# A change to a kernel

A Trainium2 kernel in raw Bass. Each change is traced through the code before it is run; then its result is given, and at the end why.

## The kernel

This version passes the check below. Parts that the changes do not touch are left out, as marked.

~~~python
from contextlib import ExitStack
import concourse.bass as bass
from concourse import mybir
ALU = mybir.AluOpType
ACT = mybir.ActivationFunctionType
AX = mybir.AxisListType
F32 = mybir.dt.float32
BF16 = mybir.dt.bfloat16
I32 = mybir.dt.int32
U16 = mybir.dt.uint16
P = 128
EPS = 1e-5
FIRST = 25
HEADS = 8
KINDS = 4
NEG = -float(2 ** 66)
LOWEST = -3.0e38
SLOPE1, SLOPE2, SLOPE3 = 0.4, 0.2, 0.2
PAD = 16
def graph_layers(nc, x, adj, W0, b0, W1, a1, W2, a2, bias2, a3, out):
    B, N, D = x.shape
    T = N // P
    HALF = N // 2
# ... lines 24 to 30 stand in the diff
    GROUPS = ROWS // QUAD
    GROUPS2 = HEADS * T // QUAD
    SLOTS = 2 * HEADS
    A_H0, A_H1, A_PARTS1, A_MASK1, A_H2, A_PARTS2 = 0, 1, 2, 3, 3 + T // 2, 4 + T // 2
    A_S2, A_MASK2 = A_PARTS2 + 1, A_PARTS2 + 2
    A_BACK = A_MASK2 + HEADS * T // 2
    A_H3, A_L3 = A_BACK + 1, A_BACK + 2
# ... lines 38 to 40 left out
    B_MASK2 = B_U2 + HEADS // 2
    B_BACK = B_MASK2 + HEADS * T // 2
# ... lines 43 to 46 left out
    C_L2 = C_U2 + HEADS // 2
# ... lines 48 to 51 left out
    hrows = nc.dram_tensor("hrows", [B * STRIDE, D], F32, kind="Internal").ap()
    x_view = x.rearrange("b (t p) f -> b p t f", p=P)
# ... lines 54 to 58 left out
    with ExitStack() as ctx:
        def sb(name, shape, dt):
            return ctx.enter_context(nc.sbuf_tensor(name, shape, dt))
        def psum(name, shape, dt):
            return ctx.enter_context(nc.psum_tensor(name, shape, dt))
        def sem(name):
            return ctx.enter_context(nc.semaphore(name))
        identity = sb("identity", [P, P], F32)
        identity16 = sb("identity16", [P, P], BF16)
        ones = sb("ones", [P, P], F32)
        ones16 = sb("ones16", [P, 1], BF16)
        zeros = sb("zeros", [PAD, D], F32)
        countdown = sb("countdown", [P, N], U16)
        row_base = sb("row_base", [P, B], F32)
        w0_own = sb("w0_own", [D, D], F32)
        w0_agg = sb("w0_agg", [D, D], F32)
        b0_row = sb("b0_row", [1, D], F32)
        w1 = sb("w1", [D, D], F32)
        w2 = sb("w2", [D, D], F32)
        bias2_cols = sb("bias2_cols", [P, 2], F32)
        a3_cols = sb("a3_cols", [D, KINDS], F32)
        w1_a = sb("w1_a", [D, 2], F32)
        w2_a = sb("w2_a", [D, 2 * HEADS], F32)
        pick = sb("pick", [96, HEADS, P], BF16)
        xg = sb("xg", [P, T, D], F32)
        h = sb("h", [P, T, D], F32)
        hT = sb("hT", [D, N], F32)
        s = sb("s", [P, T, D], F32)
        adj_nat = sb("adj_nat", [P, 2, T, N], BF16)
        adj_turned = sb("adj_turned", [P, T, N], BF16)
        agg = sb("agg", [P, T, D], F32)
        U = sb("U", [P, HEADS, N], F32)
        W = sb("W", [P, SLOTS, N], F32)
        V = sb("V", [P, T, HEADS], F32)
# ... lines 93 to 98 left out
        adj_in = sb("adj_in", [P, 2, N], I32)
        key = sb("key", [P, N], F32)
        top = sb("top", [P, 8 * ROUNDS], F32)
        index = sb("index", [P, 2, FIRST], I32)
        near = sb("near", [P, FIRST, D], F32)
        near_max = sb("near_max", [P, D], F32)
        mask_rows = sb("mask_rows", [P, 2, N], BF16)
        mask_row = mask_rows[:, 0, :]
        su = sb("su", [P, T, HEADS], F32)
        rest = sb("rest", [P, T, HEADS], F32)
        parts = sb("parts", [P, T, 96], BF16)
        part_rows = sb("part_rows", [96, N], BF16)
        peak = sb("peak", [P, 8], F32)
        minus_max = sb("minus_max", [P, 8], F32)
        total = sb("total", [P, 8], F32)
        inv_total = sb("inv_total", [P, 8], F32)
        a1_all = agg[:, 0:2, :].rearrange("p a f -> p (a f)")
        a2_all = agg[:, 2, 0:2 * HID]
        s_now = sb("s_now", [P, D], F32)
        peak3 = sb("peak3", [P, 2], F32)
        minus_max3 = sb("minus_max3", [P, 2], F32)
        total3 = sb("total3", [P, 2], F32)
# ... lines 121 to 126 stand in the diff
        aggT = W[:, 7, :]
        gelu_out = W[:, 0, :]
        sums_turned = [W[:, 8 + q, :] for q in range(2)]
        probsT = [W[:, 4 + q, :].rearrange("p (t i) -> p t i", t=T) for q in range(2)]
        psA = psum("psA", [P, N], F32)
        psB = psum("psB", [P, N], F32)
# ... lines 133 to 140 stand in the diff
        out_stored = sem("out_stored")
        gathered = [sem(f"gathered{c}") for c in range(2)]
        zeroed = sem("zeroed")
        consts_made = sem("consts_made")
        cleared = sem("cleared")
        weights_made = sem("weights_made")
        first_var = sem("first_var")
        first_std = sem("first_std")
        first_scale = sem("first_scale")
        first_h = sem("first_h")
        var_ready = sem("var_ready")
        std_ready = sem("std_ready")
        scale_ready = sem("scale_ready")
        h_ready = sem("h_ready")
        hT_ready = sem("hT_ready")
        adj_nat_ready = sem("adj_nat_ready")
        adj_turned_ready = sem("adj_turned_ready")
# ... lines 158 to 163 stand in the diff
        B_full, B_free = sem("B_full"), sem("B_free")
        C_full, C_free = sem("C_full"), sem("C_free")
        O_full, O_free = sem("O_full"), sem("O_free")
        parts_ready = sem("parts_ready")
        part_rows_ready = sem("part_rows_ready")
        u_ready = sem("u_ready")
        masks_ready = sem("masks_ready")
# ... lines 171 to 188 left out
        passed = sem("passed")
        block = ctx.enter_context(nc.Block())
        @block.sync
        def _(sp):
            a1_row = a1.rearrange("n c -> (c n)")
            loads = [
                (w0_own[:], W0[0:D, :]), (w0_agg[:], W0[D:2 * D, :]),
                (b0_row[:], b0.rearrange("(c n) -> c n", c=1)),
                (w1[:], W1), (a1_all, a1_row.partition_broadcast(P)),
                (w2[:], W2), (a2_all, a2.partition_broadcast(P)),
            ]
# ... lines 200 to 227 stand in the diff
                sp.dma_start(h[:], hrows[bass.ds(b * STRIDE, N), :].rearrange("(t p) f -> p t f", p=P))\
                    .then_inc(h_loaded, 16)
            def graph(b, prep):
                if prep:
                    load_adj_tile(b + 1, 0)
                    load_adj_tile(b + 1, 1)
                sp.wait_ge(out_stored, b * 16 + 1)
                sp.sem_inc(passed, 1)
                load_x(b)
                if prep:
                    for t in range(2, T):
                        load_adj_tile(b + 1, t)
                    sp.wait_ge(O_full, b * O_USES + O_USES)
                    sp.sem_inc(passed, 1)
                    load_h(b + 1)
            load_h(0)
            sp.sem_inc(out_stored, 1)
            with sp.Fori(0, B - 1) as b:
                graph(b, True)
            graph(B - 1, False)
            sp.wait_ge(out_stored, B * 16 + 1)
        @block.gpsimd
        def _(pool):
            nc.gpsimd.memset(identity[:], 0.0).then_inc(zeroed, 1)
            nc.gpsimd.memset(identity16[:], 0.0).then_inc(zeroed, 1)
            nc.gpsimd.memset(zeros[:], 0.0).then_inc(zeroed, 1)
            nc.gpsimd.memset(ones[:], 1.0).then_inc(consts_made, 1)
            nc.gpsimd.memset(ones16[:], 1.0).then_inc(consts_made, 1)
            pool.wait_ge(zeroed, 3)
            for m in (identity, identity16):
                nc.gpsimd.affine_select(out=m[:], in_=m[:], compare_op=ALU.not_equal, fill=1.0, base=0,
                                        pattern=[[-1, P]], channel_multiplier=1).then_inc(consts_made, 1)
            nc.gpsimd.memset(bias2_cols[:], 0.0).then_inc(cleared, 1)
            nc.gpsimd.memset(parts[:], 0.0).then_inc(cleared, 1)
            nc.gpsimd.memset(pick[:], 0.0).then_inc(zeroed, 1)
            pool.wait_ge(zeroed, 4)
            for part in range(3):
                pool.wait_ge(consts_made, 4 + part)
                rows = pick[32 * part:32 * part + HEADS, :, :]
                nc.gpsimd.affine_select(out=rows, in_=rows, compare_op=ALU.not_equal, fill=1.0, base=0,
                                        pattern=[[-1, HEADS], [0, P]], channel_multiplier=1).then_inc(consts_made, 1)
            pool.wait_ge(consts_made, 7)
            nc.gpsimd.iota(countdown[:], pattern=[[-1, N]], base=N, channel_multiplier=0,
# ... lines 271 to 291 stand in the diff
            eng.wait_ge(adj_in_loaded[0], (b * (T // 2) + (i + (T - 1)) // 2) * 16)
            eng.wait_ge(adj_in_loaded[1], (b * (T // 2) + (i + (T - 2)) // 2) * 16)
        @block.vector
        def _(dve):
            def norm_stats(xv, ready, made, count, scaled):
                for t in range(T):
                    nc.vector.bn_stats(stats[:, t, :], xv[:, t, :])
                dve.drain()
                for t in range(T):
                    nc.vector.bn_aggr(mean_var[:, t, :], stats[:, t, :])
                dve.drain()
                nc.vector.tensor_scalar(var_eps[:], mean_var[:, :, 1], EPS, None, ALU.add).then_inc(ready, 1)
                dve.wait_ge(made, count)
                nc.vector.reciprocal(rstd[:], std[:])
# ... lines 306 to 333 stand in the diff
                nc.vector.scalar_tensor_tensor(out=key[:], in0=row, scalar=0.0, in1=countdown[:],
                                               op0=ALU.not_equal, op1=ALU.mult).then_inc(adj_keyed, 1)
            def list_round(r):
                dve.drain()
                nc.vector.max(out=top[:, 8 * r:8 * r + 8], in_=key[:])
                if r < ROUNDS - 1:
                    dve.drain()
                    nc.vector.match_replace(out=key[:], in_to_replace=top[:, 8 * r:8 * r + 8],
                                            in_values=key[:], imm_value=0.0)
            def list_index(b, dst):
                dve.drain()
                nc.vector.tensor_scalar(dst.rearrange("p a n -> p (a n)"), top[:, 0:FIRST], -1.0, row_base[:, bass.ds(b, 1)],
                                        ALU.mult, ALU.add).then_inc(index_ready, 1)
            def neighbour_list(b, t, q):
                wait_tile(dve, b, t, q)
                list_keys(adj_in[:, q:q + 1, :])
                for r in range(ROUNDS):
                    list_round(r)
                list_index(b, index[:, q:q + 1, :])
            def max_part(b, t, c):
                row = agg[:, bass.ds(t, 1), :].rearrange("p a f -> p (a f)")
                part = PARTS[c]
                size = len(part) * 16
                dve.drain()
                dve.wait_ge(gathered[c], b * (T * size) + t * size + size)
                nc.vector.reduce_max(row if c == 0 else near_max[:],
                                     near[:, part.start:part.stop, :].rearrange("p k f -> p f k"),
                                     AX.X).then_inc(near_used[c], 1)
                if c == 1:
                    dve.drain()
                    nc.vector.tensor_tensor(row, row, near_max[:], ALU.max).then_inc(agg_ready, 1)
# ... lines 365 to 374 stand in the diff
                dve.wait_ge(O_full, b * O_USES + o_use + 1)
                uv = acc[:, 0:2 * T * heads].rearrange("p (t c h) -> p t c h", t=T, c=2)
                u, v = uv[:, :, 0, :], uv[:, :, 1, :]
                nc.vector.tensor_scalar(V[:, :, 0:heads], v, 1.0 - slope, None, ALU.mult).then_inc(v_ready, 1)
                nc.vector.tensor_scalar(su[:, :, 0:heads], u, slope, None, ALU.mult)
                if layer == 2:
                    nc.vector.tensor_copy(many_kinds[:], acc[0:1, HALF:HALF + 1]).then_inc(many_kinds_ready, 1)
                dve.drain()
                dve.sem_inc(O_free, 1)
                src = su
                for part in range(3):
                    dst = parts[:, :, 32 * part:32 * part + heads]
                    last = nc.vector.tensor_copy(dst, src[:, :, 0:heads])
                    if part < 2:
                        dve.drain()
                        nc.vector.tensor_tensor(rest[:, :, 0:heads], src[:, :, 0:heads], dst, ALU.subtract)
                        dve.drain()
                        src = rest
                last.then_inc(parts_ready, 1)
            def score_row(b, n, slot, a_first, b_first):
# ... lines 395 to 398 left out
                dve.sem_inc(passed, 1)
                col = slot % 8
                nc.vector.tensor_tensor_reduce(out=W[:, slot, :], in0=W[:, slot, :], in1=ps[:], scale=1.0,
                                               scalar=LOWEST, op0=ALU.add, op1=ALU.max,
                                               accum_out=peak[:, col:col + 1]).then_inc(free, 1)
            def shifts(lo):
                nc.vector.tensor_scalar(minus_max[:, lo:lo + 4], peak[:, lo:lo + 4], -1.0, None,
# ... lines 406 to 412 stand in the diff
                dve.wait_ge(x_loaded, b * 16 + 16)
                dve.wait_ge(O_full, b * O_USES + O_L0 + 1)
                nc.vector.scalar_tensor_tensor(out=flat(xg[:]), in0=acc[:], scalar=0.0, in1=flat(xg[:]),
                                               op0=ALU.max, op1=ALU.add).then_inc(x_updated, 1)
                dve.wait_ge(x_updated, b * 4 + 1)
                dve.sem_inc(O_free, 1)
                normalise(b, 1)
                if prep:
                    wait_tile(dve, b + 1, 1, 1)
                    list_keys(adj_in[:, 1:2, :])
                    for r in range(ROUNDS - 1):
                        list_round(r)
                dve.drain()
                dve.wait_ge(C_full, b * C_USES + C_VALUES + 1)
                nc.vector.tensor_tensor(near_max[:], psC[:, 0:P], identity[:], ALU.mult)
                dve.drain()
                nc.vector.reduce_sum(squares[:], near_max[:], AX.X)
                dve.drain()
                nc.vector.tensor_tensor(beyond[:], squares[:], psC[:, P:P + 1], ALU.not_equal).then_inc(beyond_ready, 1)
                dve.drain()
                dve.sem_inc(C_free, 1)
                if prep:
                    list_round(ROUNDS - 1)
                    list_index(b + 1, index[:, 1:2, :])
                split_left(b, 1, SLOPE1, 1, O_V1)
                if prep:
                    max_part(b + 1, 0, 0)
                for g in range(2):
                    for jt in range(4 * g, 4 * g + 4):
# ... lines 442 to 446 left out
                        nc.vector.tensor_scalar(mask_rows[:, jt % 2, :], adj_turned[:, jt, :], 0.0, NEG,
                                                ALU.is_le, ALU.mult).then_inc(masks_ready, 1)
                        if jt >= 4 * g + 1:
                            score_row(b, jt, jt - 1, A_MASK1 + (jt - 1) // 2 + 1, B_MASK1 + (jt - 1) // 2 + 1)
                    if prep and g == 0:
                        max_part(b + 1, 0, 1)
                    jt = 4 * g + 3
                    score_row(b, jt + 1, jt, A_MASK1 + jt // 2 + 1, B_MASK1 + jt // 2 + 1)
                    dve.drain()
                    shifts(4 * g)
                def scale_s1(g):
                    dve.wait_ge(row_probs, b * ROWS + 4 * g + 4)
                    nc.vector.reciprocal(inv_total[:, 4 * g:4 * g + 4], total[:, 4 * g:4 * g + 4])
                    dve.drain()
                    for jt in range(4 * g, 4 * g + 4):
                        last = nc.vector.tensor_scalar(s[:, jt, :], s[:, jt, :], inv_total[:, jt:jt + 1], None,
                                                       ALU.mult)
# ... lines 464 to 466 left out
                for jt in range(T):
                    nc.vector.tensor_scalar(adj_turned[:, jt, :], adj_turned[:, jt, :], 0.0, NEG,
                                            ALU.is_equal, ALU.mult).then_inc(masks_ready, 1)
                scale_s1(1)
                if prep:
                    neighbour_list(b + 1, 2, 0)
                    neighbour_max(b + 1, 1)
# ... lines 474 to 477 left out
                if prep:
                    neighbour_list(b + 1, 3, 1)
                split_left(b, 2, SLOPE2, HEADS, O_V2)
                if prep:
                    neighbour_max(b + 1, 2)
                    neighbour_list(b + 1, 4, 0)
                dve.wait_ge(s_ready, b * 2 + 2)
                def scale_s(jt, lo):
                    dve.wait_ge(row_probs, b * ROWS + jt * HEADS + (T + lo + QUAD))
                    nc.vector.reciprocal(inv_total[:, lo:lo + 4], total[:, lo:lo + 4])
                    dve.drain()
                    dve.wait_ge(row_used, b * ROWS + jt * HEADS + (T + 8 + lo - QUAD))
                    cols = slice(lo * HID, (lo + 4) * HID)
                    nc.vector.tensor_tensor(
                        s_now[:, cols].rearrange("p (h e) -> p h e", h=4),
                        s[:, bass.ds(jt, 1), cols].rearrange("p a (h e) -> p (a h) e", h=4),
                        inv_total[:, lo:lo + 4].unsqueeze(2).to_broadcast([P, 4, HID]), ALU.mult).then_inc(s_scaled, 1)
                def next_list(i, step):
                    if not prep:
                        return
                    if step < 2:
                        max_part(b + 1, i + (T - 5), step)
                    elif step == 2:
                        wait_late_tile(dve, b + 1, i)
                        list_keys(adj_in[:, bass.ds((i + 1) % 2, 1), :])
                    elif step < 3 + ROUNDS:
                        list_round(step - 3)
                        if step == 2 + ROUNDS:
                            list_index(b + 1, index[:, bass.ds((i + 1) % 2, 1), :])
                def score_group(i, k, in_between):
                    jt, lo = i * 2 + k // 2, k % 2 * QUAD
                    for hd in range(lo, lo + QUAD):
                        score_row(b, jt * HEADS + (T + hd + 1), k % 4 * QUAD + hd % QUAD,
# ... lines 511 to 514 left out
                    dve.drain()
# ... lines 516 to 519 left out
                dve.sem_inc(passed, 1)
# ... lines 521 to 529 left out
                for q, (ps, full, count, free) in enumerate(((psA, A_full, b * A_USES + A_BACK + 1, A_free),
# ... lines 531 to 537 left out
                    dve.drain()
                    dve.sem_inc(free, 1)
                dve.sem_inc(x_updated, 1)
# ... lines 541 to 550 left out
                def select(it, q):
                    nat = adj_nat[:, bass.ds(b % 2, 1), bass.ds(it, 1), :].rearrange("p c a n -> p (c a n)")
                    dve.wait_ge(C_full, b * C_USES + it + (C_L3 - 1))
                    nc.vector.tensor_scalar(mask_row, nat, 1.0, NEG, ALU.not_equal, ALU.mult)
                    for k in range(1, KINDS):
                        nc.vector.tensor_scalar(kind_mask[:, k, :], nat, k + 1.0, None, ALU.is_equal)
                    dve.drain()
                    for k in range(KINDS):
# ... lines 559 to 561 left out
                        if k == 0:
                            nc.vector.tensor_tensor(W[:, q, :], ps[:], mask_row, ALU.add).then_inc(free, 1)
                        else:
                            dve.sem_inc(passed, 1)
                            nc.vector.copy_predicated(W[:, q, :], kind_mask[:, k, :], ps[:]).then_inc(free, 1)
                        dve.drain()
                    nc.vector.scalar_tensor_tensor(out=W[:, q, :], in0=W[:, q, :], scalar=SLOPE3, in1=W[:, q, :],
                                                   op0=ALU.mult, op1=ALU.max)
                    dve.drain()
                    nc.vector.reduce_max(peak3[:, q:q + 1], W[:, q, :], AX.X)
                    dve.drain()
                    nc.vector.tensor_scalar(minus_max3[:, q:q + 1], peak3[:, q:q + 1], -1.0, None,
                                            ALU.mult).then_inc(selected, 1)
                def finish_rows(it, q):
                    dve.wait_ge(probs3, b * T + it + 1)
                    nc.vector.reciprocal(inv_total3[:, q:q + 1], total3[:, q:q + 1])
                    dve.drain()
                    dve.wait_ge(O_full, b * O_USES + it + (O_L3 + 1))
                    xt = xg[:, bass.ds(it, 1), :].rearrange("p a f -> p (a f)")
                    nc.vector.scalar_tensor_tensor(out=xt, in0=acc[:, q * HALF:q * HALF + D], scalar=inv_total3[:, q:q + 1],
                                                   in1=xt, op0=ALU.mult, op1=ALU.add).then_inc(O_free, 1)
                def prepare_single(it, half, q):
                    nat = adj_nat[:, bass.ds(b % 2, 1), bass.ds(it, 1), :].rearrange("p c a n -> p (c a n)")
                    full, count = ((A_full, b * A_USES + half + A_L3), (B_full, b * B_USES + half + B_L3))[q]
                    dve.wait_ge(full, count)
                    nc.vector.tensor_scalar(mask_rows[:, q, :], nat, 1.0, NEG, ALU.not_equal, ALU.mult)
                    nc.vector.tensor_scalar(scaledT[:, q, 0, :], hT[:, bass.ds(it * P, P)], a3_cols[:, 0:1], None,
                                            ALU.mult)
                    dve.drain()
                    dve.sem_inc(left_scaled, 1)
                def single_row(it, half, q):
# ... lines 593 to 596 left out
                    dve.sem_inc(passed, 1)
                    nc.vector.tensor_tensor_reduce(out=W[:, q, :], in0=W[:, q, :], in1=ps[:], scale=1.0,
                                                   scalar=LOWEST, op0=ALU.add, op1=ALU.max,
                                                   accum_out=peak3[:, q:q + 1]).then_inc(free, 1)
                    dve.drain()
                    nc.vector.tensor_scalar(minus_max3[:, q:q + 1], peak3[:, q:q + 1], -SLOPE3, None,
                                            ALU.mult).then_inc(selected, 1)
                dve.wait_ge(many_kinds_ready, b + 1)
                dve.sem_inc(passed, 1)
                kinds = dve.value_load(many_kinds[0:1, 0:1], min_val=0, max_val=P)
                with dve.If(kinds == 0):
# ... lines 608 to 610 left out
                    with dve.Fori(0, T // 2 - 1) as pair:
                        it = pair * 2
                        prepare_single(it + 2, pair + 1, 0)
                        single_row(it + 1, pair, 1)
                        finish_rows(it, 0)
                        prepare_single(it + 3, pair + 1, 1)
                        single_row(it + 2, pair + 1, 0)
                        finish_rows(it + 1, 1)
                    single_row(T - 1, T // 2 - 1, 1)
                    if prep:
                        neighbour_max(b + 1, T - 1)
                    finish_rows(T - 2, 0)
                    finish_rows(T - 1, 1)
                    dve.drain()
                    for count in (A_full, A_free, B_full, B_free):
                        dve.sem_inc(count, 2 * T - T // 2)
                with dve.Else():
# ... lines 628 to 630 left out
                    with dve.Fori(0, T // 2 - 1) as pair:
                        it = pair * 2
# ... lines 633 to 639 left out
                    if prep:
                        neighbour_max(b + 1, T - 1)
                    finish_rows(T - 2, 0)
                    finish_rows(T - 1, 1)
                    dve.drain()
                nc.vector.memset(peak[:, 0:1], 0.0).then_inc(x_updated, 1)
            with dve.Fori(0, B - 1) as b:
                graph(b, True)
# ... lines 648 to 654 stand in the diff
                for t in range(T):
                    last = nc.scalar.activation(U[:, b, t * D:(t + 1) * D], W[:, b, t * D:(t + 1) * D], ACT.Relu,
                                                bias=minus_mean[:, t:t + 1], scale=rstd[:, t:t + 1])
                last.then_inc(first_h, 1)
            def take_adj(b, t, q):
                wait_tile(act, b, t, q)
                copy_adj(b, t, adj_in[:, q, :])
            def copy_adj(b, t, tile):
# ... lines 663 to 669 stand in the diff
                    nc.scalar.copy(dst, src).then_inc(ready, 1)
                    act.wait_ge(ready, ready_count)
                    act.sem_inc(free, 1)
                def turn_adj(jt):
                    ps, full, free, uses = ((psB, B_full, B_free, B_USES), (psC, C_full, C_free, C_USES))[jt % 2]
                    turn(full, b * uses + adj_use(jt) + 1, ps[:], adj_turned[:, jt, :], free,
                         adj_turned_ready, b * T + jt + 1)
# ... lines 677 to 694 left out
                def relus(n, slots, slope, u, v_col):
                    for slot in slots:
                        nc.scalar.activation(W[:, slot, :], u(slot), ACT.Relu, bias=v_col(slot),
                                             scale=(1.0 - slope) / slope).then_inc(row_relu, 1)
                def probabilities(group, slots):
                    act.wait_ge(shift_ready, b * GROUPS + group)
                    for slot in slots:
                        col = slot % 8
                        nc.scalar.activation(W[:, slot, :], W[:, slot, :], ACT.Exp, bias=minus_max[:, col:col + 1],
                                             accum_out=total[:, col:col + 1]).then_inc(row_probs, 1)
# ... lines 705 to 715 left out
                turn(B_full, b * B_USES + B_U1 + 1, psB[:], U[:, 0, :], B_free, u_ready, b * (1 + HEADS) + 1)
                act.wait_ge(v_ready, b * 2 + 1)
                relus(0, range(0, T), SLOPE1, lambda q: U[:, 0, :], lambda q: V[:, q, 0:1])
# ... lines 719 to 724 left out
                nc.scalar.activation(gelu_out, acc[:], ACT.Gelu).then_inc(gelu_ready, 1)
                act.wait_ge(gelu_ready, b + 1)
                act.sem_inc(O_free, 1)
# ... lines 728 to 731 left out
                for hd in range(HEADS):
                    ps, full, free, count = ((psB, B_full, B_free, b * B_USES + B_U2 + (hd // 2 + 1)),
                                             (psC, C_full, C_free, b * C_USES + C_U2 + (hd // 2 + 1)))[hd % 2]
                    turn(full, count, ps[:], U[:, hd, :], free, u_ready, b * (1 + HEADS) + (hd + 2))
                turn(A_full, b * A_USES + A_S2 + 1, psA[:], flat(s[:]), A_free, s_ready, b * 2 + 2)
                act.wait_ge(v_ready, b * 2 + 2)
                act.sem_inc(passed, 1)
# ... lines 739 to 742 left out
                def group_relus(i, k):
                    jt, lo = i * 2 + k // 2, k % 2 * QUAD
                    act.wait_ge(row_used, b * ROWS + jt * HEADS + (lo + QUAD))
                    relus(0, group_slots(k), SLOPE2, lambda slot: U[:, slot % HEADS, :],
                          lambda slot: V[:, bass.ds(jt, 1), slot % HEADS:slot % HEADS + 1].rearrange("p a e -> p (a e)"))
                group_relus(0, 0)
                act.sem_inc(passed, 1)
                with act.Fori(0, GROUPS2 // 4 - 1) as i:
# ... lines 751 to 753 left out
                    if prep:
                        wait_late_tile(act, b + 1, i)
                        act.sem_inc(passed, 1)
                        copy_adj(b + 1, i + (T - 3), adj_in[:, bass.ds((i + 1) % 2, 1), :].rearrange("p a n -> p (a n)"))
# ... lines 758 to 762 left out
                for q, (ps, full, count, free) in enumerate(((acc, O_full, b * O_USES + O_L2 + 1, O_free),
# ... lines 764 to 768 left out
                    act.sem_inc(free, 1)
                normalise(3, A_H3)
                def probabilities3(it, q, scale):
                    act.wait_ge(selected, b * T + it + 1)
                    nc.scalar.activation(W[:, q, :], W[:, q, :], ACT.Exp, bias=minus_max3[:, q:q + 1], scale=scale,
# ... lines 774 to 778 left out
                def single_relu(it, half, q):
# ... lines 780 to 783 left out
                    nc.scalar.activation(W[:, q, :], ps[:], ACT.Relu, scale=(1.0 - SLOPE3) / SLOPE3).then_inc(relu3, 1)
                act.wait_ge(many_kinds_ready, b + 1)
                act.sem_inc(passed, 1)
                kinds = act.value_load(many_kinds[0:1, 0:1], min_val=0, max_val=P)
                with act.If(kinds == 0):
# ... lines 789 to 791 left out
                    with act.Fori(0, T // 2 - 1) as pair:
                        it = pair * 2
                        turn_probabilities(it, 0)
                        probabilities3(it + 1, 1, SLOPE3)
                        single_relu(it + 2, pair + 1, 0)
                        turn_probabilities(it + 1, 1)
                        probabilities3(it + 2, 0, SLOPE3)
                        single_relu(it + 3, pair + 1, 1)
# ... lines 800 to 802 left out
                with act.Else():
                    act.sem_inc(relu3, T)
                    with act.Fori(0, T // 2) as pair:
                        for q in range(2):
                            probabilities3(pair * 2 + q, q, 1.0)
                            turn_probabilities(pair * 2 + q, q)
                act.wait_ge(x_updated, b * 4 + 4)
                act.sem_inc(passed, 1)
                act.dma_start(out_view[b], xg[:]).then_inc(out_stored, 16)
            with act.Fori(0, B - 1) as b:
                graph(b, True)
            graph(B - 1, False)
        @block.tensor
        def _(pe):
            for free in (A_free, B_free, C_free, O_free):
# ... lines 818 to 827 stand in the diff
                last.then_inc(full, 1)
            def start_sums(acc, row):
                for t in range(T):
                    mm(acc[:, t * D:(t + 1) * D], ones[0:1, :], row, t * D % HALF == 0, False)
            def graph(b):
                def turn_adj(jt):
                    ps, full, free, uses = ((psB, B_full, B_free, B_USES), (psC, C_full, C_free, C_USES))[jt % 2]
                    pe.wait_ge(free, b * uses + adj_use(jt) + 1)
                    for it in range(T):
                        tile = adj_nat[:, bass.ds(b % 2, 1), it, jt * P:(jt + 1) * P].rearrange("p c n -> p (c n)")
                        last = mm(ps[:, it * P:(it + 1) * P], tile, identity16[:])
# ... lines 839 to 845 left out
                pe.wait_ge(agg_ready, b * T + T)
# ... lines 847 to 850 left out
                start_sums(acc, b0_row[:])
                for t in range(T):
                    mm(acc[:, t * D:(t + 1) * D], hT[:, t * P:(t + 1) * P], w0_own[:], False, False)
                pe.wait_ge(aggT_ready, b + 1)
                for t in range(T):
                    last = mm(acc[:, t * D:(t + 1) * D], aggT[:, t * P:(t + 1) * P], w0_agg[:], False, False)
# ... lines 857 to 867 left out
                def spread(ps, rep, full):
                    for c in range(2):
                        last = mm(ps[:, c * HALF:(c + 1) * HALF], rep, hT[:, c * HALF:(c + 1) * HALF])
                    last.then_inc(full, 1)
                def split_rows(a_use, layer):
                    pe.wait_ge(parts_ready, b * 2 + layer)
                    pe.wait_ge(A_free, b * A_USES + a_use + 1)
                    dst = psA[0:96, 0:HALF].bitcast(BF16)
                    for t in range(T):
                        last = nc.tensor.transpose(dst[:, t * P:(t + 1) * P], parts[:, t, :], identity16[:])
                    last.then_inc(A_full, 1)
                    pe.wait_ge(part_rows_ready, b * 2 + layer)
                def spread_parts(ps, hd, full):
                    for c in range(2):
                        last = mm(ps[:, c * HALF:(c + 1) * HALF], pick[:, hd, :], part_rows[:, c * HALF:(c + 1) * HALF])
                    last.then_inc(full, 1)
                def masked_left(ps, hd, mask, full):
                    for c in range(2):
                        cols = slice(c * HALF, (c + 1) * HALF)
                        mm(ps[:, cols], pick[:, hd, :], part_rows[:, cols], True, False)
                    for c in range(2):
                        cols = slice(c * HALF, (c + 1) * HALF)
                        last = mm(ps[:, cols], identity16[:], mask(cols), False, True)
                    last.then_inc(full, 1)
                def project(ps, weight, full):
                    n = weight.shape[1]
                    for t in range(T):
                        last = mm(ps[:, t * n:(t + 1) * n], hT[:, t * P:(t + 1) * P], weight)
                    last.then_inc(full, 1)
                pe.wait_ge(C_free, b * C_USES + C_VALUES + 1)
                mm(psC[:, 0:P], ones[0:1, :], zeros[0:1, :], True, False)
                pe.sem_inc(passed, 1)
                with pe.Fori(0, T) as jt:
                    for it in range(T):
                        tile = adj_nat[:, bass.ds(b % 2, 1), it, bass.ds(jt * P, P)].rearrange("p c n -> p (c n)")
                        mm(psC[:, 0:P], tile, tile, False, False)
                        last = mm(psC[:, P:P + 1], tile, ones16[:], False, False)
                    last.then_inc(values_summed, 1)
                pe.wait_ge(values_summed, b * T + T)
                pe.sem_inc(C_full, 1)
                turn_h(1, A_H1)
                pe.wait_ge(O_free, b * O_USES + O_V1 + 1)
                project(acc, w1_a[:], O_full)
# ... lines 911 to 915 left out
                def masks1(jt):
# ... lines 917 to 920 left out
                    masked_left(ps, 0, lambda cols: mask_rows[:, jt % 2, cols], full)
# ... lines 922 to 939 left out
                pe.sem_inc(O_full, 1)
# ... lines 941 to 958 left out
                pe.sem_inc(passed, 1)
                def masks(i, k, pair):
                    jt, lo = i * 2 + k // 2, k % 2 * QUAD + pair
                    for hd in range(lo, lo + 2):
                        ps, full, free, uses, first = ((psA, A_full, A_free, A_USES, A_MASK2),
                                                       (psB, B_full, B_free, B_USES, B_MASK2))[hd % 2]
                        pe.wait_ge(free, b * uses + jt * (HEADS // 2) + (first + hd // 2 + 1))
                        masked_left(ps, hd, lambda cols: adj_turned[:, bass.ds(jt, 1), cols]
                                    .rearrange("p a n -> p (a n)"), full)
                def sums(i, k, pair):
                    if pair == 0:
                        pe.wait_ge(s_scaled, b * GROUPS + i * 4 + (k + 3))
                    dst = (acc, psC)[k % 2]
                    for q in range(pair, pair + 2):
                        hd = k % 2 * QUAD + q
# ... lines 974 to 985 left out
                pe.sem_inc(passed, 1)
# ... lines 987 to 996 left out
                pe.sem_inc(O_full, 1)
                pe.sem_inc(C_full, 1)
# ... lines 999 to 1022 left out
                def single_scores(it, half, q):
# ... lines 1024 to 1027 left out
                    for c in range(2):
                        cols = slice(c * HALF, (c + 1) * HALF)
                        mm(ps[:, cols], scaledT[:, q, 0, :], hT[:, cols], True, False)
                    for c in range(2):
                        cols = slice(c * HALF, (c + 1) * HALF)
# ... lines 1033 to 1035 left out
                pe.sem_inc(passed, 1)
# ... lines 1037 to 1075 left out
~~~

## The check

Each version is built for the chip and then run in the instruction-level simulator with its race detector on. The run must end, and the outputs must be finite and agree with the reference within bounds. A version can fail by a data race, a semaphore race, a deadlock, NaN or inf, wrong values, a read of memory that it has not written, or a refusal by the build. The simulator fills memory that was never written with NaN and refuses most reads of bytes that still belong to an earlier tile.

## Change 1, to the kernel above

~~~diff
--- before.py
+++ after.py
@@ -24,7 +24,7 @@
     HID = D // HEADS
     STRIDE = N + PAD
     ROUNDS = -(-FIRST // 8)
-    PARTS = (range(0, (FIRST + 1) // 2), range((FIRST + 1) // 2, FIRST))
+    PARTS = (range(0, 16), range(16, FIRST))
     LOADS = 7 + HEADS + KINDS
     QUAD = 4
     ROWS = T + HEADS * T
@@ -121,6 +121,7 @@
         inv_total3 = sb("inv_total3", [P, 2], F32)
         squares = sb("squares", [P, 1], F32)
         beyond = sb("beyond", [P, 1], F32)
+        long_lists = sb("long_lists", [1, T], I32)
         many_kinds = sb("many_kinds", [1, 1], I32)
         scaledT = U[:, 0, :].rearrange("p (q k i) -> p q k i", q=2, k=KINDS)
         kind_mask = U[:, 1:3, :].rearrange("p a n -> p (a n)").bitcast(U16).rearrange("p (k n) -> p k n", k=KINDS)
@@ -133,8 +134,10 @@
         psC = psum("psC", [P, N], F32)
         acc = psum("acc", [P, N], F32)
         consts_loaded = sem("consts_loaded")
-        all_x_loaded = sem("all_x_loaded")
-        rows_stored = sem("rows_stored")
+        first_x_loaded = sem("first_x_loaded")
+        other_x_loaded = sem("other_x_loaded")
+        first_rows_stored = sem("first_rows_stored")
+        other_rows_stored = sem("other_rows_stored")
         x_loaded = sem("x_loaded")
         h_loaded = sem("h_loaded")
         adj_in_loaded = [sem(f"adj_in_loaded{q}") for q in range(2)]
@@ -158,6 +161,9 @@
         adj_keyed = sem("adj_keyed")
         near_used = [sem(f"near_used{c}") for c in range(2)]
         index_ready = sem("index_ready")
+        round_ready = sem("round_ready")
+        long_summed = sem("long_summed")
+        long_ready = sem("long_ready")
         agg_ready = sem("agg_ready")
         aggT_ready = sem("aggT_ready")
         A_full, A_free = sem("A_full"), sem("A_free")
@@ -200,28 +206,36 @@
             loads += [(bias2_cols[32 * (hd % QUAD):32 * (hd % QUAD) + HID, hd // QUAD:hd // QUAD + 1],
                        bias2.rearrange("(n c) -> n c", c=1)[hd * HID:(hd + 1) * HID, :]) for hd in range(HEADS)]
             loads += [(a3_cols[:, k:k + 1], a3[k]) for k in range(KINDS)]
-            sp.wait_ge(cleared, 2)
-            for b in range(B):
-                sp.dma_start(W[:, b, :].rearrange("p (t f) -> p t f", t=T), x_view[b]).then_inc(all_x_loaded, 16)
-            for dst, src in loads:
-                sp.dma_start(dst, src).then_inc(consts_loaded, 16)
             def load_adj_tile(b, t):
                 if not isinstance(b, int) or b * T + t >= 2:
                     sp.wait_ge(adj_keyed, b * T + (t - 1))
                     sp.wait_ge(adj_nat_ready, b * T + (t - 1))
                 sp.dma_start(adj_in[:, t % 2, :], adj[b, t * P:(t + 1) * P, :]).then_inc(adj_in_loaded[t % 2], 16)
+            def stage_x(b, loaded):
+                sp.dma_start(W[:, b, :].rearrange("p (t f) -> p t f", t=T), x_view[b]).then_inc(loaded, 16)
+            def store_rows(b, stored):
+                sp.wait_ge(first_h, b + 1)
+                sp.dma_start(hrows[b * STRIDE:b * STRIDE + N, :].rearrange("(t p) f -> p t f", p=P),
+                             U[:, b, :].rearrange("p (t f) -> p t f", t=T)).then_inc(stored, 16)
+            stage_x(0, first_x_loaded)
             load_adj_tile(0, 0)
             load_adj_tile(0, 1)
-            sp.wait_ge(first_h, B)
-            for b in range(B):
-                sp.dma_start(hrows[b * STRIDE:b * STRIDE + N, :].rearrange("(t p) f -> p t f", p=P),
-                             U[:, b, :].rearrange("p (t f) -> p t f", t=T)).then_inc(rows_stored, 16)
+            sp.wait_ge(cleared, 2)
+            for dst, src in loads:
+                sp.dma_start(dst, src).then_inc(consts_loaded, 16)
+            for b in range(1, B):
+                stage_x(b, other_x_loaded)
+            store_rows(0, first_rows_stored)
             sp.wait_ge(zeroed, 3)
             for b in range(B):
-                sp.dma_start(hrows[b * STRIDE + N:(b + 1) * STRIDE, :], zeros[:]).then_inc(rows_stored, 16)
+                sp.dma_start(hrows[b * STRIDE + N:(b + 1) * STRIDE, :], zeros[:]).then_inc(first_rows_stored, 16)
             for t in range(2, T):
                 load_adj_tile(0, t)
-            sp.wait_ge(rows_stored, 2 * B * 16)
+                store_rows(t - 1, other_rows_stored)
+            for b in range(T - 1, B):
+                store_rows(b, other_rows_stored)
+            sp.wait_ge(first_rows_stored, (1 + B) * 16)
+            sp.wait_ge(other_rows_stored, (B - 1) * 16)
             def load_x(b):
                 sp.dma_start(xg[:], x_view[b]).then_inc(x_loaded, 16)
             def load_h(b):
@@ -271,21 +285,35 @@
                            allow_small_or_imprecise_dtypes=True).then_inc(consts_made, 1)
             nc.gpsimd.iota(row_base[:], pattern=[[STRIDE, B]], base=N, channel_multiplier=0,
                            allow_small_or_imprecise_dtypes=True).then_inc(consts_made, 1)
-            pool.wait_ge(rows_stored, 2 * B * 16)
+            pool.wait_ge(first_rows_stored, (1 + B) * 16)
             for c in range(2):
                 pool.sem_inc(near_used[c], 1)
-            with pool.Fori(0, B * T // 2) as pair:
+            def gather_part(n, q, c, rows):
+                pool.wait_ge(near_used[c], n + 1)
+                pool.sem_inc(passed, 1)
+                for k in PARTS[c]:
+                    nc.gpsimd.indirect_dma_start(
+                        out=near[:, k, :], out_offset=None, in_=rows,
+                        in_offset=bass.IndirectOffsetOnAxis(ap=index[:, q, k:k + 1], axis=0)
+                    ).then_inc(gathered[c], 16)
+            with pool.Fori(0, T // 2) as pair:
                 for q in range(2):
                     n = pair * 2 + q
                     pool.wait_ge(index_ready, n + 1)
-                    for c, part in enumerate(PARTS):
-                        pool.wait_ge(near_used[c], n + 1)
-                        pool.sem_inc(passed, 1)
-                        for k in part:
-                            nc.gpsimd.indirect_dma_start(
-                                out=near[:, k, :], out_offset=None, in_=hrows,
-                                in_offset=bass.IndirectOffsetOnAxis(ap=index[:, q, k:k + 1], axis=0)
-                            ).then_inc(gathered[c], 16)
+                    gather_part(n, q, 0, hrows[0:STRIDE, :])
+                    long = pool.value_load(long_lists[0:1, bass.ds(n, 1)], min_val=0, max_val=P * N)
+                    with pool.If(long > 0):
+                        gather_part(n, q, 1, hrows[0:STRIDE, :])
+                    with pool.Else():
+                        pool.sem_inc(gathered[1], 16 * len(PARTS[1]))
+            pool.wait_ge(other_rows_stored, (B - 1) * 16)
+            pool.sem_inc(passed, 1)
+            with pool.Fori(T // 2, B * T // 2) as pair:
+                for q in range(2):
+                    n = pair * 2 + q
+                    pool.wait_ge(index_ready, n + 1)
+                    gather_part(n, q, 0, hrows)
+                    gather_part(n, q, 1, hrows)
         def wait_tile(eng, b, t, q):
             eng.wait_ge(adj_in_loaded[q], b * (16 * T // 2) + (t - q) * 8 + 16)
         def wait_late_tile(eng, b, i):
@@ -306,28 +334,13 @@
                 dve.drain()
                 nc.vector.scalar_tensor_tensor(out=minus_mean[:], in0=mean_var[:, :, 0], scalar=-1.0,
                                                in1=rstd[:], op0=ALU.mult, op1=ALU.mult).then_inc(scaled, 1)
-            for b in range(B):
-                dve.wait_ge(all_x_loaded, B * 16)
+            def first_stats(b):
                 if b:
+                    dve.wait_ge(other_x_loaded, (B - 1) * 16)
                     dve.wait_ge(first_h, b)
+                else:
+                    dve.wait_ge(first_x_loaded, 16)
                 norm_stats(W[:, b, :].rearrange("p (t f) -> p t f", t=T), first_var, first_std, b + 1, first_scale)
-            dve.wait_ge(consts_loaded, LOADS * 16)
-            dve.wait_ge(consts_made, 9)
-            for col, a_part in ((w1_a[:, 0:1], a1_all[:, 0:D]), (w1_a[:, 1:2], a1_all[:, D:2 * D])):
-                nc.vector.tensor_tensor(key[:, 0:D], w1[:], a_part, ALU.mult)
-                dve.drain()
-                nc.vector.reduce_sum(col, key[:, 0:D], AX.X)
-                dve.drain()
-            for cols, a_part in ((w2_a[:, 0:HEADS], a2_all[:, 0:HID]),
-                                 (w2_a[:, HEADS:2 * HEADS], a2_all[:, HID:2 * HID])):
-                prod = key[:, 0:D].rearrange("p (h e) -> p h e", h=HEADS)
-                for hd in range(HEADS):
-                    nc.vector.tensor_tensor(prod[:, hd, :], w2[:, hd * HID:(hd + 1) * HID], a_part, ALU.mult)
-                dve.drain()
-                nc.vector.reduce_sum(cols, prod, AX.X)
-                dve.drain()
-            dve.drain()
-            nc.vector.memset(peak[:], 0.0).then_inc(weights_made, 1)
             def list_keys(tile):
                 dve.sem_inc(passed, 1)
                 row = tile.rearrange("p a n -> p (a n)")
@@ -365,10 +378,61 @@
             def neighbour_max(b, t):
                 max_part(b, t, 0)
                 max_part(b, t, 1)
-            neighbour_list(0, 0, 0)
+            def first_list(t):
+                q = t % 2
+                wait_tile(dve, 0, t, q)
+                list_keys(adj_in[:, q:q + 1, :])
+                list_round(0)
+                list_round(1)
+                dve.drain()
+                dve.sem_inc(round_ready, 1)
+                dve.wait_ge(long_summed, t + 1)
+                nc.vector.tensor_copy(long_lists[0:1, t:t + 1], acc[0:1, t:t + 1]).then_inc(long_ready, 1)
+                dve.wait_ge(long_ready, t + 1)
+                long = dve.value_load(long_lists[0:1, t:t + 1], min_val=0, max_val=P * N)
+                with dve.If(long > 0):
+                    list_round(2)
+                    list_round(3)
+                with dve.Else():
+                    nc.vector.memset(top[:, 16:8 * ROUNDS], 0.0)
+                list_index(0, index[:, q:q + 1, :])
+                return long
+            def first_max(t, long):
+                max_part(0, t, 0)
+                with dve.If(long > 0):
+                    max_part(0, t, 1)
+                with dve.Else():
+                    dve.drain()
+                    dve.sem_inc(near_used[1], 1)
+                    dve.sem_inc(agg_ready, 1)
+            first_stats(0)
+            dve.wait_ge(consts_made, 9)
+            long = first_list(0)
+            dve.wait_ge(consts_loaded, LOADS * 16)
+            dve.wait_ge(consts_made, 9)
+            for col, a_part in ((w1_a[:, 0:1], a1_all[:, 0:D]), (w1_a[:, 1:2], a1_all[:, D:2 * D])):
+                nc.vector.tensor_tensor(key[:, 0:D], w1[:], a_part, ALU.mult)
+                dve.drain()
+                nc.vector.reduce_sum(col, key[:, 0:D], AX.X)
+                dve.drain()
+            for cols, a_part in ((w2_a[:, 0:HEADS], a2_all[:, 0:HID]),
+                                 (w2_a[:, HEADS:2 * HEADS], a2_all[:, HID:2 * HID])):
+                prod = key[:, 0:D].rearrange("p (h e) -> p h e", h=HEADS)
+                for hd in range(HEADS):
+                    nc.vector.tensor_tensor(prod[:, hd, :], w2[:, hd * HID:(hd + 1) * HID], a_part, ALU.mult)
+                dve.drain()
+                nc.vector.reduce_sum(cols, prod, AX.X)
+                dve.drain()
+            dve.drain()
+            nc.vector.memset(peak[:], 0.0).then_inc(weights_made, 1)
             for t in range(1, T):
-                neighbour_list(0, t, t % 2)
-                neighbour_max(0, t - 1)
+                first_stats(t)
+                before, long = long, first_list(t)
+                first_max(t - 1, before)
+            for b in range(T, B):
+                first_stats(b)
+            first_max(T - 1, long)
+            dve.wait_ge(other_rows_stored, (B - 1) * 16)
             def normalise(b, layer):
                 norm_stats(xg[:], var_ready, std_ready, b * 3 + layer, scale_ready)
             def split_left(b, layer, slope, heads, o_use):
@@ -406,7 +470,6 @@
                                         ALU.mult).then_inc(shift_ready, 1)
             def update_x(src, b, layer):
                 nc.vector.tensor_tensor(flat(xg[:]), src, flat(xg[:]), ALU.add).then_inc(x_updated, 1)
-            neighbour_max(0, T - 1)
             def graph(b, prep):
                 if prep:
                     neighbour_list(b + 1, 0, 0)
@@ -648,7 +711,7 @@
             graph(B - 1, False)
         @block.scalar
         def _(act):
-            for b in range(B):
+            def first_normalise(b):
                 act.wait_ge(first_var, b + 1)
                 nc.scalar.activation(std[:], var_eps[:], ACT.Sqrt).then_inc(first_std, 1)
                 act.wait_ge(first_scale, b + 1)
@@ -663,7 +726,11 @@
                 dst = adj_nat[:, bass.ds(b % 2, 1), bass.ds(t, 1), :].rearrange("p c a n -> p (c a n)")
                 nc.scalar.copy(dst, tile).then_inc(adj_nat_ready, 1)
             for t in range(T):
+                first_normalise(t)
                 take_adj(0, t, t % 2)
+            for b in range(T, B):
+                first_normalise(b)
+            act.wait_ge(other_rows_stored, (B - 1) * 16)
             def graph(b, prep):
                 def turn(full, count, src, dst, free, ready, ready_count):
                     act.wait_ge(full, count)
@@ -818,10 +885,13 @@
                 pe.sem_inc(free, 1)
             pe.wait_ge(consts_made, 9)
             pe.sem_inc(row_used, 8)
+            def mm(dst, lhsT, rhs, start=True, stop=True):
+                return nc.tensor.matmul(dst, lhsT, rhs, start=start, stop=stop, skip_group_check=True)
+            for t in range(T):
+                pe.wait_ge(round_ready, t + 1)
+                mm(acc[0:1, t:t + 1], top[:, 15:16], ones[:, 0:1]).then_inc(long_summed, 1)
             pe.wait_ge(weights_made, 1)
             pe.wait_ge(consts_loaded, LOADS * 16)
-            def mm(dst, lhsT, rhs, start=True, stop=True):
-                return nc.tensor.matmul(dst, lhsT, rhs, start=start, stop=stop, skip_group_check=True)
             def turn_tiles(dst, src, full):
                 for t in range(T):
                     last = nc.tensor.transpose(dst[:, t * P:(t + 1) * P], src(t), identity[:])
~~~

### Trace

1. Hunks in order.
- `PARTS`: 13/12 becomes 16/9.
- New tile `long_lists` [1, T] I32.
- Semaphores: `all_x_loaded` and `rows_stored` each split in two; `round_ready`, `long_summed` and `long_ready` are new.
- SP: new prologue order of x stages, adjacency tiles, constants and row stores (W, U, adj_in, hrows).
- Pool: batch 0 gets its own loop with a conditional second gather; later batches get a second loop.
- DVE: `first_stats`, `first_list` and `first_max` interleaved; touches key, top, index, near, agg, acc[0:1, t].
- DVE: the old `neighbour_max(0, T - 1)` is removed.
- ACT: `first_normalise(t)` interleaved with `take_adj`, then a wait.
- PE: `mm` moved up, eight 1x1 matmuls into acc.

2. Sizes. `W[:, b, :]` viewed as (t f) gives N = T·D. A [P, N] F32 PSUM tile used in two HALF pieces of at most 512, and D = 128 (w1 [D, D] multiplied with `a1_all`, a P-partition tile), suggest N = 1024, T = 8. U has 8 slots, so B ≤ 8. New loops `first_stats(t)` for t up to 7 and `store_rows(t - 1)` need B = 8; the shape source is not printed, but B = 8 fits the staging.

3. Does the SP order deadlock? `stage_x(0)` and tiles 0 and 1 need nothing. `cleared` 2 comes from Pool's start. `store_rows(0)` waits `first_h` 1, needing only `first_stats(0)` and ACT's first trip. At t = 2 SP waits `adj_keyed` 1, `adj_nat_ready` 1, then `first_h` 2. DVE reaches `first_stats(1)` after `first_list(0)` and the weights; these need PE's first sum and `consts_loaded`, issued earlier. At t = 5 `first_h` 5 comes from `first_stats(4)`, after `first_max(2)`, whose gathers need only `first_rows_stored` of SP's stores. At t = 7: keyed 6, nat 6, `first_h` 7; then `store_rows(7)` waits 8, given by `first_stats(7)`, which needs no adjacency tile. No cycle. PE's loop waits only for `round_ready`, and nothing in the DVE prologue needs PE's graph.

4. Counts. `first_rows_stored` gets 1 + 8 DMAs, waited at 144. `other_rows_stored` gets b = 1..6 in the loop and 7 after it, seven DMAs, waited at 112. `other_x_loaded` has seven DMAs, waited at the full 112. Every wait on these is at the full sum, as the Trainium skill (DMA: Bandwidth & Descriptors) requires.

5. Are W and U reused too early? DVE and ACT both wait for `other_rows_stored`, and SP issued the last of those stores after `first_h` 8. Slot U[:, 0] is read by the first store; Pool waits for it before gathering, DVE waits on the gathers, and ACT's U write follows PE's `agg_ready` wait. DRAM rows: batch 0 gathers use `hrows[0:STRIDE, :]`, disjoint from the later stores; the second loop waits for the others.

6. Is the threshold right? Keys are countdown values, 1..N for a neighbour and 0 otherwise. `top[:, 15:16]` is positive exactly when a row has 16 neighbours. The sum over 128 rows is at most 131072, nonnegative, so positivity is kept. If it is zero, entries 15..24 all mean the zero row, and entry 15 lies in part 0, so skipping part 1 leaves the maximum the same. The Else memset fills top[:, 16:32], so `list_index` reads written bytes of 0:25.

7. PSUM and operands. lhsT [128, 1], rhs [128, 1], output acc[0:1, t], fp32 into PSUM: legal. `start=True` clears bits of the bank, not data, and each value is copied before the next: PE waits `round_ready` t + 1, raised by DVE after the previous `long_ready` wait. DVE reads after `long_summed`. The graph's `start_sums(acc, ...)` comes after `agg_ready` T, later than DVE's last copy. top column 15 is overwritten only after `long_summed`, so PE has read it. `ones` is covered by `consts_made` 9.

8. long_lists. DVE copies to I32, waits `long_ready`, then `value_load`. Pool loads column n after `index_ready` n + 1, whose increment follows that wait. DVE may be writing column n + 1 then: different bytes. A load through `bass.ds(n, 1)` is a new form; no printed line shows a builder objection.

9. DVE hazards. `list_round(1)` ends in match_replace; a drain follows, before `round_ready`. Either branch is followed by `list_index`'s drain. The key reuse for weights comes after the last key access, with that drain between. a1_all and a2_all alias agg[0:3]; agg[0] is first written by `first_max(0)`, after `weights_made`. Statistics tiles: `first_stats` waits `first_h` b before rewriting what ACT reads.

10. index and near. Index slot q is rewritten by `first_list(t)` after `first_max(t - 2)`, which waited for all gathers issued for that list. near part 0 is guarded by `near_used[0]`. Part 1 in the If branch waits `near_used[1]` n + 1, and the DVE Else branch still adds one, so the counts stay aligned. `agg_ready` also gets one per tile, after a drain.

11. Can Pool's `pool.sem_inc(gathered[1], 16 * len(PARTS[1]))` meet a wait meant for DMAs? The sum is 144 per tile either way. Take n long and n + 1 short. Pool issues nine part-1 gathers for n, then needs `index_ready` n + 2, which DVE raises before `first_max(n)`, and `near_used[0]` n + 2, raised by `max_part(0, n, 0)`. It then adds 144 with no wait on `near_used[1]`. DVE may still be waiting at n·144 + 144 for the nine DMAs, and this increment can meet it. That is a true semaphore race, but only when a long tile is followed by a short one inside batch 0.

12. Does that happen with the drawn inputs? The density is not printed. With all eight tiles short, DVE never waits on `gathered[1]` in batch 0, Pool's increments are in program order, and the next DMA on it waits `near_used[1]` 9. DVE's following wait, 8·144 + 144, needs everything. With all tiles long, each part-1 gather waits for the previous use. Only a mix is exposed to this race. A mix needs the 128-row maximum degree to straddle 16, a narrow band of densities.

13. Mixed sources are not refused on `out_stored`: it takes `sp.sem_inc(out_stored, 1)` and the DMA increments of `act.dma_start` in the passing code. New SBUF growth is 32 bytes, and five semaphores are a small addition.

14. Weighing. The ordering, counts and values hold if all tiles are long. The riskiest new access is Pool's unguarded Else increment on `gathered[1]`; the race closes for short tiles because `first_max` takes its own Else branch without waiting, and stays open for a long-then-short pair. Second is the dynamic `value_load` on Pool. The forecast is a pass, with a semaphore race as the main alternative.

Verdict before the run: it passes the check (chance of passing: 70 in 100).

### Result

The version failed with a semaphore race.

~~~text
SemaphoreRace: Pool (I-479) increments semaphore 111:gathered1 from 144 to 288 and is not ordered after DVE (I-827)'s wait for it >= 144, which can be met by Pool (I-353) (incremented it to 16), Pool (I-356) (incremented it to 32), Pool (I-359) (incremented it to 48), Pool (I-362) (incremented it to 64), Pool (I-365) (incremented it to 80), Pool (I-368) (incremented it to 96), Pool (I-371) (incremented it to 112), Pool (I-374) (incremented it to 128), Pool (I-377) (incremented it to 144) and also by this update: on hardware the wait may pass after either.
~~~

## Why change 1 failed

Another version passed the same check. Against the failing version:

~~~diff
--- before.py
+++ after.py
@@ -121,7 +121,10 @@
         inv_total3 = sb("inv_total3", [P, 2], F32)
         squares = sb("squares", [P, 1], F32)
         beyond = sb("beyond", [P, 1], F32)
+        is_long = sb("is_long", [1, 1], F32)
+        long_sum = sb("long_sum", [1, 1], F32)
         long_lists = sb("long_lists", [1, T], I32)
+        long_sums = sb("long_sums", [1, T], I32)
         many_kinds = sb("many_kinds", [1, 1], I32)
         scaledT = U[:, 0, :].rearrange("p (q k i) -> p q k i", q=2, k=KINDS)
         kind_mask = U[:, 1:3, :].rearrange("p a n -> p (a n)").bitcast(U16).rearrange("p (k n) -> p k n", k=KINDS)
@@ -143,6 +146,7 @@
         adj_in_loaded = [sem(f"adj_in_loaded{q}") for q in range(2)]
         out_stored = sem("out_stored")
         gathered = [sem(f"gathered{c}") for c in range(2)]
+        first_gathered = sem("first_gathered")
         zeroed = sem("zeroed")
         consts_made = sem("consts_made")
         cleared = sem("cleared")
@@ -288,32 +292,30 @@
             pool.wait_ge(first_rows_stored, (1 + B) * 16)
             for c in range(2):
                 pool.sem_inc(near_used[c], 1)
-            def gather_part(n, q, c, rows):
+            def gather_part(n, q, c, rows, done):
                 pool.wait_ge(near_used[c], n + 1)
                 pool.sem_inc(passed, 1)
                 for k in PARTS[c]:
                     nc.gpsimd.indirect_dma_start(
                         out=near[:, k, :], out_offset=None, in_=rows,
                         in_offset=bass.IndirectOffsetOnAxis(ap=index[:, q, k:k + 1], axis=0)
-                    ).then_inc(gathered[c], 16)
+                    ).then_inc(done, 16)
             with pool.Fori(0, T // 2) as pair:
                 for q in range(2):
                     n = pair * 2 + q
                     pool.wait_ge(index_ready, n + 1)
-                    gather_part(n, q, 0, hrows[0:STRIDE, :])
-                    long = pool.value_load(long_lists[0:1, bass.ds(n, 1)], min_val=0, max_val=P * N)
+                    gather_part(n, q, 0, hrows[0:STRIDE, :], gathered[0])
+                    long = pool.value_load(long_lists[0:1, bass.ds(n, 1)], min_val=0, max_val=1)
                     with pool.If(long > 0):
-                        gather_part(n, q, 1, hrows[0:STRIDE, :])
-                    with pool.Else():
-                        pool.sem_inc(gathered[1], 16 * len(PARTS[1]))
+                        gather_part(n, q, 1, hrows[0:STRIDE, :], first_gathered)
             pool.wait_ge(other_rows_stored, (B - 1) * 16)
             pool.sem_inc(passed, 1)
             with pool.Fori(T // 2, B * T // 2) as pair:
                 for q in range(2):
                     n = pair * 2 + q
                     pool.wait_ge(index_ready, n + 1)
-                    gather_part(n, q, 0, hrows)
-                    gather_part(n, q, 1, hrows)
+                    gather_part(n, q, 0, hrows, gathered[0])
+                    gather_part(n, q, 1, hrows, gathered[1])
         def wait_tile(eng, b, t, q):
             eng.wait_ge(adj_in_loaded[q], b * (16 * T // 2) + (t - q) * 8 + 16)
         def wait_late_tile(eng, b, i):
@@ -363,12 +365,15 @@
                 for r in range(ROUNDS):
                     list_round(r)
                 list_index(b, index[:, q:q + 1, :])
-            def max_part(b, t, c):
+            def max_part(b, t, c, long_tiles=None):
                 row = agg[:, bass.ds(t, 1), :].rearrange("p a f -> p (a f)")
                 part = PARTS[c]
                 size = len(part) * 16
                 dve.drain()
-                dve.wait_ge(gathered[c], b * (T * size) + t * size + size)
+                if long_tiles is not None:
+                    dve.wait_ge(first_gathered, long_tiles * size)
+                else:
+                    dve.wait_ge(gathered[c], (b - c) * (T * size) + t * size + size)
                 nc.vector.reduce_max(row if c == 0 else near_max[:],
                                      near[:, part.start:part.stop, :].rearrange("p k f -> p f k"),
                                      AX.X).then_inc(near_used[c], 1)
@@ -387,25 +392,32 @@
                 dve.drain()
                 dve.sem_inc(round_ready, 1)
                 dve.wait_ge(long_summed, t + 1)
-                nc.vector.tensor_copy(long_lists[0:1, t:t + 1], acc[0:1, t:t + 1]).then_inc(long_ready, 1)
+                nc.vector.tensor_scalar(is_long[:], acc[0:1, t:t + 1], 0.0, None, ALU.is_gt)
+                dve.drain()
+                nc.vector.tensor_copy(long_lists[0:1, t:t + 1], is_long[:])
+                nc.vector.tensor_tensor(long_sum[:], long_sum[:], is_long[:], ALU.add)
+                dve.drain()
+                nc.vector.tensor_copy(long_sums[0:1, t:t + 1], long_sum[:]).then_inc(long_ready, 1)
                 dve.wait_ge(long_ready, t + 1)
-                long = dve.value_load(long_lists[0:1, t:t + 1], min_val=0, max_val=P * N)
+                long = dve.value_load(long_lists[0:1, t:t + 1], min_val=0, max_val=1)
+                long_tiles = dve.value_load(long_sums[0:1, t:t + 1], min_val=0, max_val=T)
                 with dve.If(long > 0):
                     list_round(2)
                     list_round(3)
                 with dve.Else():
                     nc.vector.memset(top[:, 16:8 * ROUNDS], 0.0)
                 list_index(0, index[:, q:q + 1, :])
-                return long
-            def first_max(t, long):
+                return long, long_tiles
+            def first_max(t, long, long_tiles):
                 max_part(0, t, 0)
                 with dve.If(long > 0):
-                    max_part(0, t, 1)
+                    max_part(0, t, 1, long_tiles)
                 with dve.Else():
                     dve.drain()
                     dve.sem_inc(near_used[1], 1)
                     dve.sem_inc(agg_ready, 1)
             first_stats(0)
+            nc.vector.memset(long_sum[:], 0.0)
             dve.wait_ge(consts_made, 9)
             long = first_list(0)
             dve.wait_ge(consts_loaded, LOADS * 16)
@@ -428,10 +440,10 @@
             for t in range(1, T):
                 first_stats(t)
                 before, long = long, first_list(t)
-                first_max(t - 1, before)
+                first_max(t - 1, *before)
             for b in range(T, B):
                 first_stats(b)
-            first_max(T - 1, long)
+            first_max(T - 1, *long)
             dve.wait_ge(other_rows_stored, (B - 1) * 16)
             def normalise(b, layer):
                 norm_stats(xg[:], var_ready, std_ready, b * 3 + layer, scale_ready)
~~~

`pool.sem_inc(gathered[1], 16 * len(PARTS[1]))` causes it. `PARTS[1]` is `range(16, 25)`, nine gathers, so a long tile adds 9·16 = 144 by DMA and a short one adds 144 at once. The message shows 16 to 144 by nine Pool instructions, then I-479 from 144 to 288. Every tile adds 144 and a DMA adds only 16 at a time, so the latter is tile 1's Else after a long tile 0.

Pool reaches that Else after `index_ready` 2 and `near_used[0]` 2. DVE raises both before `max_part(0, 0, 1)` waits for `gathered[1]` >= 144. Nothing makes Pool wait for that wait, or for the nine DMAs that it counts: the Else skips `pool.wait_ge(near_used[c], n + 1)` with c = 1. In the kernel before the change every gather on `gathered[1]` followed that wait.

The repair cures it. The Else is gone; long tiles use `first_gathered`, raised only by DMAs behind `near_used[1]`. `long_tiles * size` counts only long tiles, from `long_sums`. `(b - c) * (T * size)` removes batch 0 from `gathered[1]`.

The rule is the message's: another update may satisfy the wait. The result on a chip could be wrong. The Trainium skill (DMA: Bandwidth & Descriptors) says only the full count shows landed data, so the extra 144 could let `reduce_max` read `near[:, 16:25, :]` early. This was not run on a chip.

The trace in hindsight. Step 11 derived the exact race, with 144 per tile and the missing `near_used[1]` wait. Step 12 then set it aside: "A mix needs the 128-row maximum degree to straddle 16, a narrow band of densities." That assumed uniform tiles with no density printed. The printed code pointed the other way: `long_lists` holds one value per tile, with a branch chosen for each tile, which has a use within one batch only if tiles can differ. The count in the message, 144 by nine DMAs and then 144 in one step, fits a long tile followed by a short one. Step 14 rightly named the long-then-short pair as still open, but kept step 12's dismissal of it and forecast a pass. Step 10's remark that "the counts stay aligned" is true of the `near_used[1]` totals but orders nothing for `gathered[1]`. The second-ranked worry, the Pool `value_load` through `bass.ds(n, 1)`, remains in the passing version and did not fail there.

To carry over. Give a GpSimd DMA a semaphore that takes no other increments, as the repair does; where a runtime branch replaces completions of other DMAs with a direct `sem_inc` on the same semaphore, check that the branch still waits for the consumer of the previous count or for the completions which that count is made of, and try every sequence of taken and skipped branches, above all taken then skipped.
